# A change to a kernel

A Trainium2 kernel in raw Bass for eight cores. Each change is traced through the code before it is run; then its result is given, and at the end why.

## The inputs

The reference program's inputs, by name, type and shape, before any split over the cores:

~~~text
L0_attn_x: float32 [2, 4096, 2048]
L0_attn_w_dq: float32 [2048, 128]
L0_attn_gamma_q: float32 [128]
L0_attn_w_uq: float32 [128, 2048]
L0_attn_w_dkv: float32 [2048, 192]
L0_attn_gamma_kv: float32 [128]
L0_attn_w_ukv: float32 [128, 1280]
L0_attn_w_o: float32 [4096, 2048]
L0_ffn_w_up: float32 [4096, 2048]
L0_ffn_w_down: float32 [2048, 4096]
~~~

## The kernel

This version passes the check below. Parts that the changes do not touch are left out, as marked.

~~~python
import contextlib
import numpy as np
import ml_dtypes
import concourse.bass as bass
import concourse.mybir as mybir
from concourse.bass_utils import run_bass_kernel_spmd
F32 = mybir.dt.float32
BF16 = mybir.dt.bfloat16
FP16 = mybir.dt.float16
I32 = mybir.dt.int32
I16 = mybir.dt.int16
AF = mybir.ActivationFunctionType
# ... lines 13 to 15 left out
B, S, D = 2, 4096, 2048
H, NKV = 16, 4
# ... lines 18 to 23 left out
P = 128
NCH = 8
OWN = 8
# ... lines 27 to 29 left out
class Counts:
    def __init__(self, at=None):
        self.known = at
        self.at = {}
        self.n = {}
    def up(self, sem, *name, by=1):
        self.n[sem] = self.n.get(sem, 0) + by
# ... lines 37 to 42 left out
    def now(self, sem):
        return self.n.get(sem, 0)
# ... lines 45 to 50 left out
def attention_pairs():
    pairs = []
    for i in range(OWN):
        for g in range(NKV):
# ... lines 55 to 57 left out
            for kt in range(0, 4 * i, 2):
                runs.append(([(kt, 0, 0, 512), (kt + 1, 0, 512, 512)], False))
            for r, (tiles, diag) in enumerate(runs):
                pairs.append(Pair(n, tiles, diag, r == 0, r == len(runs) - 1))
    return pairs
PAIRS = attention_pairs()
# ... lines 64 to 68 left out
    while _at in SUM_AT or PAIRS[_at].diag:
        _at += 1
    SUM_AT[_at] = _k
STREAM = [("x", k) for k in range(32)]
for k in range(16):
    STREAM += [("wo", 2 * k), ("ws", 3 * k), ("wo", 2 * k + 1), ("ws", 3 * k + 1), ("ws", 3 * k + 2)]
# ... lines 75 to 82 stand in the diff
for _p, _it in enumerate(STREAM):
    _s = _p % 5 if _p < N5 else (0, 1, 2, 5)[(_p - N5) % 4]
    SLOT[_it], PRIOR[_it] = _s, _user[_s]
    _uses[_s] += 1
    _user[_s] = _it
    LAND[_it] = 16 * _uses[_s]
RING_END = {s: [it for it in STREAM[:N5] if SLOT[it] == s][-1] for s in (3, 4)}
# ... lines 90 to 94 left out
def _write(c):
    nc = bass.Bass("TRN2", target_bir_lowering=False,
                   detect_race_conditions=False)
    def din(name, shape, dtype=F32):
        return nc.dram_tensor(name, list(shape), dtype,
                              kind="ExternalInput").ap()
    x_pc = din("x_pc", (32, P, D))
    x_own = din("x_own", (OWN * P, D))
# ... lines 103 to 111 left out
    out_own = nc.dram_tensor("out_own", [OWN * P, D], F32,
# ... lines 113 to 118 left out
    with top:
# ... lines 120 to 124 left out
        def at(name, cols, dtype, off, rows=P):
            return nc.alloc_sbuf_tensor_at(name, [rows, cols], dtype, offset=off)
# ... lines 127 to 131 left out
        R_I = region(16384)
        R_S = region(4096)
        Q4 = [at(f"q4_{i}", D, BF16, R_Q + 4096 * i) for i in range(OWN)]
        ring = [at(f"ring{i}", D, F32, R_R + 8192 * i) for i in range(3)]
        ring += [at(f"ring{i + 3}", D, F32, R_Y + 8192 * i) for i in range(2)]
        ring += [at("ring5", D, F32, R_I)]
# ... lines 138 to 165 left out
        ksq = at("ksq", D, BF16, R_I)
        qsq = at("qsq", D, BF16, R_I + 4096)
        wuqf = at("wuqf", D, F32, R_I + 8192)
        wuvf = at("wuvf", 8 * CKV, F32, R_W)
        Wp = [at(f"wp{h}", D, BF16, R_W + 4096 * h) for h in range(H)]
        wob = [at(f"wob{i}", D, BF16, R_I + 4096 * ((i + 2) % 4)) for i in range(4)]
# ... lines 172 to 177 left out
        def dg_of(n):
            return dgE if n < 4 else dg[n % 2]
        hT = at("hT", 32 * 1024, BF16, R_W)
        hTi = at("hTi", 32 * 1024, I16, R_W)
        hmx = at("hmx", 1024, F32, R_I + 8192)
        idenf = at("idenf", P, F32, R_I + 12288)
        y2 = [at(f"y2_{t}", D, F32, R_Y + 8192 * t) for t in range(4)]
        y2 += [at(f"y2_{t + 4}", D, F32, R_Q + 8192 * t) for t in range(4)]
        yt = [at(f"yt{i}", D, F32, R_K + 16384 + 8192 * i) for i in range(2)]
        y1 = y2[0:4] + [yt[t % 2] for t in range(4)]
        xqA = at("xqA", OWN * D, BF16, R_Q)
        xqT = [xqA[:, t * D:(t + 1) * D] for t in range(OWN)]
        xq = [at(f"xq{t}", D, FP16, R_Q + 4096 * t) for t in range(OWN)]
        wq = [at(f"wq{i}", D, BF16, R_K + 4096 * i) for i in range(8)]
        rl = [at(f"rl{i}", 512, F32, R_S + 2048 * i) for i in range(2)]
        def small(name, cols, dtype=F32):
            nbytes = cols * (2 if dtype == BF16 else 4)
            return at(name, cols, dtype, region((nbytes + 31) // 32 * 32))
        constb = small("constb", NCB, BF16)
        iden, selb = constb[:, 0:P], constb[:, 160:292]
        onesb = small("onesb", P, BF16)
        onesf = small("onesf", P)
        wsum = small("wsum", NPC)
        wt = small("wt", 4)
        km = small("km", 8)
        qm = small("qm", 8)
        kmx = small("kmx", 1)
        rt = small("rt", 8)
        bounds_at = region(256)
        ex, negB = at("ex", 32, F32, bounds_at), at("negB", 32, F32, bounds_at + 128)
        iden16 = at("iden16", P, FP16, bounds_at)
        rec = small("rec", 12)
        supv, rsupv, sdnv, rsdnv = small("supv", 1), small("rsupv", 1), small("sdnv", 1), small("rsdnv", 1)
        sq1, sq127, srow2 = small("sq1", OWN), small("sq127", OWN), small("srow2", OWN)
# ... lines 212 to 217 stand in the diff
        assert end[0] <= nc.sbuf_usable_end, end[0] - nc.sbuf_usable_end
        ps = top.enter_context(nc.psum_tensor("ps", [P, 4096], F32))
        psb = ps.bitcast(BF16)
        psh = ps.bitcast(FP16)
        def bank(b):
            return ps[:, b * 512:(b + 1) * 512]
# ... lines 224 to 232 left out
        xres_landed = [sem(f"xres_landed{t}") for t in range(OWN)]
        spilled = [sem(f"x1_spilled{t}") for t in range(4)]
        res_landed = [sem(f"res_landed{t}") for t in range(4)]
        out_stored = sem("out_stored")
        pe1, dve1, act1, pool1 = sem("pe_kv"), sem("dve_kv"), sem("act_kv"), sem("pool_kv")
        pe2, dve2, act2, pool2 = sem("pe_att"), sem("dve_att"), sem("act_att"), sem("pool_att")
        pe3, dve3, act3 = sem("pe_out"), sem("dve_out"), sem("act_out")
        pe4_, dve4_, act4_, pool4_ = sem("ffn_pe"), sem("ffn_dve"), sem("ffn_act"), sem("ffn_pool")
        NCONST = 2 * 16
        FEW, EARLY = 5, 8
        BOUNDS = ((0, FEW), (FEW, OWN))
# ... lines 244 to 249 left out
            return 6 if n < 4 else 7
        SUMS_AT, SPREAD_AT = {}, {}
        for n_ in range(32):
            k_ = LAST_OF[n_] + 2 if n_ >= 4 else EARLY + 3 * n_
            SUMS_AT.setdefault(k_, []).append(n_)
# ... lines 255 to 262 stand in the diff
                        yield q, half
        UP_BANK = ((4, 5, 0, 1), (2, 3, 6, 7))
        TURN_BANK, SCALE_BANK = (5, 3), (4, 6)
        DOWN_BANK = ((5, 0, 1, 2, 3, 7, 4, 5),) + ((0, 1, 2, 6, 3, 7, 4, 5),) * 3
        def consumed(e, item):
# ... lines 268 to 270 left out
            elif kind == "wo":
                e.wait_ge(pool2, c("pool2", "wo", k))
            elif kind == "ws" and k < 48:
                e.wait_ge(dve2, c("dve2", "ws", k))
            elif kind == "ws":
# ... lines 276 to 280 left out
        with nc.Block() as blk:
            @blk.sync
            def _(s):
                sources = {"x": x_pc, "wo": wo_pc, "ws": w_pc, "wf": w_pc}
# ... lines 285 to 289 left out
                def residual(t):
                    s.dma_start(out=y1[t][:], in_=x_own[t * P:(t + 1) * P, :]).then_inc(xres_landed[t], 16)
                s.dma_start(out=wdkvf[:], in_=wdkv_t).then_inc(wdkv_landed, 16)
                s.dma_start(out=wdqf[:], in_=wdq_t).then_inc(wdq_landed, 16)
                for item in STREAM[:N5]:
# ... lines 295 to 298 left out
                    elif item == ("x", 4):
# ... lines 300 to 302 left out
                residual(0)
                residual(1)
                for item in STREAM[N5:N5 + 2]:
                    piece(item)
                s.wait_ge(pe2, c("pe2", "pv", len(PAIRS) - 1))
                s.wait_ge(pe2, c("pe2", "wunit", 63))
                residual(2)
                residual(3)
                for item in STREAM[N5 + 2:N5 + 6]:
                    piece(item)
                residual(4)
# ... lines 314 to 323 stand in the diff
                    landed(p, ("x", n))
                    if n >= 4:
                        p.wait_ge(pe1, c("pe1", "x", n - 4))
                    src = ring[SLOT[("x", n)]]
                    p.tensor_copy(ap3(xo[n % 4], 0, [[512, P], [P, 4], [32, 4], [1, 32]]),
# ... lines 329 to 332 left out
                def ksquare(r):
# ... lines 334 to 337 left out
                    p.tensor_tensor(ksq[:], k_, k_, op=ALU.mult).then_inc(pool1, 1)
                    c.up("pool1", "ksq", r)
                def qsquare(r):
# ... lines 341 to 343 left out
                    p.tensor_tensor(qsq[:], Q4[r][:], Q4[r][:], op=ALU.mult).then_inc(pool1, 1)
# ... lines 345 to 351 left out
                p.tensor_tensor(w3, w3, ap3(constf, 2, [[NCF, P], [0, 8], [1, P]]), op=ALU.mult).then_inc(pool1, 1)
# ... lines 353 to 357 left out
                p.tensor_tensor(ap3(wuvb, 0, [[1024, P], [P, 8], [1, P]]), w3,
                                ap3(gw0, 0, [[8, P], [1, 8], [0, P]]), op=ALU.subtract).then_inc(pool1, 1)
# ... lines 360 to 363 left out
                for n in range(32):
                    landed(p, ("wo", n))
                    if n >= 4:
                        p.wait_ge(pe2, c("pe2", "wunit", 4 * ((n - 4) // 2) + 3))
                    elif n == 2:
                        p.wait_ge(pe1, c("pe1", "qn", NCH - 1))
                    p.tensor_copy(wob[n % 4][:], ring[SLOT[("wo", n)]][:]).then_inc(pool2, 1)
                    c.up("pool2", "wo", n)
                def clip(n):
                    if n >= 8:
                        p.wait_ge(pe4_, c("pe", "w", n - 8))
                    elif n == 4:
                        p.wait_ge(dve3, c("dve3", "xq", 7))
                        p.wait_ge(spilled[2], 16)
                        p.wait_ge(spilled[3], 16)
                    p.wait_ge(dve4_, c("dve", "wint", n))
# ... lines 380 to 391 stand in the diff
            def _(e):
                def main(r, k):
                    at0 = (r % 2) * 1024
                    if r == 0 and k == 0:
                        e.wait_ge(dve1, c("dve1", "wdkv"))
# ... lines 397 to 414 left out
                def turn(r):
# ... lines 416 to 420 left out
                    for j in range(4):
                        e.transpose(bankb(4)[:, j * P:(j + 1) * P], zt[:, (4 * r + j) * P:(4 * r + j + 1) * P], iden)
                    o_ = 2 * ((r % 2) * 1024 + 896)
                    e.transpose(psb[:, o_:o_ + P], cqb[:], iden)
                    for j in range(4):
                        i = e.transpose(psb[64:128, 4 * 1024 + 512 + j * P:4 * 1024 + 512 + (j + 1) * P],
                                        krb[:, j * 64:(j + 1) * 64], iden)
# ... lines 428 to 450 left out
                def qturn(r):
                    e.wait_ge(dve1, c("dve1", "qrope", r))
                    e.wait_ge(act1, c("act1", "uq", r, 2))
                    for h in range(H):
                        i = e.transpose(bankb(5 + h // 8)[:, h % 8 * P:(h % 8 + 1) * P], qtok[:, h * P:(h + 1) * P], iden)
# ... lines 456 to 465 left out
                def qnorm(r):
# ... lines 467 to 469 left out
                    elif r == 6:
# ... lines 471 to 500 left out
                def scores(k):
                    p_ = PAIRS[k]
                    i_, g = p_.n // 4, p_.n % 4
# ... lines 504 to 506 left out
                    elif k == 1:
# ... lines 508 to 512 left out
                    for kt, j, o_, w in p_.tiles:
# ... lines 514 to 518 left out
                        i = e.matmul(ps[:, at0 + o_:at0 + o_ + w], Kf[:, ko:ko + P], rhs, start=True, stop=not p_.diag)
                        if p_.diag:
                            i = e.matmul(ap3(ps, at0 + o_, [[4096, P], [w // 4, 4], [1, 32]]), iden,
                                         ap3(constb, P, [[NCB, P], [0, 4], [1, 32]]), start=False, stop=True)
                    i.then_inc(pe2, 1)
                    c.up("pe2", "s", k)
                def values(k):
                    p_ = PAIRS[k]
                    e.wait_ge(act2, c("act2", "exp", k))
                    if p_.first and p_.n >= 6:
                        e.wait_ge(dve2, c("dve2", "o", p_.n - 2))
                    elif p_.first and p_.n == 5:
                        e.wait_ge(dve1, c("dve1", "qT", 7))
                    elif p_.first and p_.n == 4:
                        e.wait_ge(dve1, c("dve1", "qred", 6))
                    elif p_.first and p_.n >= 1:
                        e.wait_ge(dve2, c("dve2", "o", p_.n - 1))
                    elif p_.first:
                        e.wait_ge(pool1, c("pool1", "z"))
                    ob = slot_bank(p_.n) * 512
                    for a, (kt, j, o_, w) in enumerate(p_.tiles):
                        dst = ap3(ps, ob + 32 * j, [[4096, P], [P, 4], [1, P - 32 * j]]) if j else ps[:, ob:ob + 512]
                        i = e.matmul(dst, zt[:, kt * P:(kt + 1) * P], E[k % 3][:, o_:o_ + w],
                                     start=p_.first and a == 0, stop=p_.last and a == 1)
                    i.then_inc(pe2, 1)
                    c.up("pe2", "pv", k)
                def unit(u):
# ... lines 546 to 556 left out
                    i.then_inc(pe2, 1)
                    c.up("pe2", "wunit", u)
                def sums(n):
# ... lines 560 to 562 left out
                    elif n:
# ... lines 564 to 569 left out
                    i.then_inc(pe2, 1)
                    c.up("pe2", "l", n)
                def spread(n):
                    e.wait_ge(dve2, c("dve2", "dg", n))
                    e.matmul(bank(norm_bank(n)), onesb[:], dg_of(n)[:], start=True, stop=True).then_inc(pe2, 1)
                    c.up("pe2", "bc", n)
# ... lines 576 to 605 left out
                for k in range(EARLY, NP_ + 5):
# ... lines 607 to 612 left out
                    elif k == 25:
# ... lines 614 to 616 left out
                    for n in SPREAD_AT.get(k, ()):
                        spread(n)
                    for n in SUMS_AT.get(k, ()):
# ... lines 620 to 622 left out
                def out(t, k):
                    if t:
                        e.wait_ge(dve3, c("dve3", "y", t - 1, k))
                    elif k == 0:
# ... lines 627 to 634 left out
                def xturn(t):
                    e.wait_ge(dve3, c("dve3", "xq", t))
                    if t:
                        e.wait_ge(dve3, c("dve3", "xT", t - 1))
                        e.wait_ge(act3, c("act3", "xT", t - 1))
                    else:
                        e.wait_ge(dve3, c("dve3", "su"))
                    for half in range(2):
                        for b in range(8):
                            dc = half * 8 + b
                            i = e.transpose(bankh(6 + half)[:, b * P:(b + 1) * P], xq[t][:, dc * P:(dc + 1) * P], iden16[:])
                        i.then_inc(pe3, 1)
                        c.up("pe3", "xT", t, half)
                for t in range(OWN):
                    for k in range(4):
                        out(t, k)
                        if t == 0 and k == 0:
                            e.wait_ge(dve3, c("dve3", "wtu"))
                            e.matmul(bank(7)[:, 0:2], onesf[:], wt[:, 0:2], start=True, stop=True).then_inc(pe3, 1)
# ... lines 654 to 659 stand in the diff
                        e.wait_ge(dve4_, c("dve", "h", ic - 1, b, half))
                    else:
                        e.wait_ge(dve3, c("dve3", "xT", 4 * half + 3))
                        e.wait_ge(act3, c("act3", "xT", 4 * half + 3))
                        if bnk < 4:
                            e.wait_ge(dve3, c("dve3", "y", 7, bnk))
                        elif bnk == 7:
                            e.wait_ge(dve4_, c("dve", "sd"))
                    last = b == 3 and half == 1
                    for k in range(16):
# ... lines 670 to 672 left out
                        i = e.matmul(bank(bnk), wq[n % 8][:, k % 4 * 512 + b * P:k % 4 * 512 + (b + 1) * P],
                                     ap3(xqA, half * 4 * D + k * P, [[OWN * D, P], [D, 4], [1, P]]),
# ... lines 675 to 680 left out
                        elif ic == 7 and k == 8 and (b, half) == (1, 1):
# ... lines 682 to 686 left out
                def turn_largest(half):
                    e.wait_ge(dve4_, c("dve", "hmx", half))
                    e.wait_ge(dve4_, c("dve", "h", 7, 1, half))
                    for j in range(4):
                        i = e.matmul(bank(TURN_BANK[half])[:, j * P:(j + 1) * P],
                                     hmx[:, half * 512 + j * P:half * 512 + (j + 1) * P], idenf[:], start=True, stop=True)
                    i.then_inc(pe4_, 1)
                    c.up("pe", "turn", half)
                def spread_scale(half):
                    e.wait_ge(dve4_, c("dve", "hscale", half))
                    e.wait_ge(dve4_, c("dve", "h", 7, 2 * half, half))
                    for j in range(4):
                        i = e.matmul(bank(SCALE_BANK[half])[:, j * P:(j + 1) * P],
                                     ap3(sc, 24 + 4 * half + j, [[48, P], [0, P]]), idenf[:], start=True, stop=True)
                    i.then_inc(pe4_, 1)
                    c.up("pe", "scale", half)
                def down_first(half):
                    for k in range(32):
# ... lines 705 to 707 left out
                        if k % 2 == 0:
                            e.wait_ge(act4_, c("act", "conv", half, k // 2))
                        for q in range(4 * half, 4 * half + 4):
                            if k == 0:
                                if q == 0:
                                    e.wait_ge(dve4_, c("dve", "turned", 0))
                                elif q == 3:
                                    e.wait_ge(dve4_, c("dve", "h", 7, 0, 1))
                                elif q == 4:
                                    e.wait_ge(dve4_, c("dve", "turned", 1))
                                elif q == 5:
                                    e.wait_ge(dve4_, c("dve", "h", 7, 3, 1))
                                elif q == 6:
                                    e.wait_ge(dve4_, c("dve", "round", 0, 15))
                                elif q == 7:
                                    e.wait_ge(dve4_, c("dve", "y", 0, 0))
# ... lines 724 to 736 left out
                        elif half == 0 and k == 23:
                            spread_scale(1)
                def down(oc, q, half):
                    if half == 0:
                        if oc > 1:
                            e.wait_ge(dve4_, c("dve", "y", oc - 1, q))
                        elif q == 3:
                            e.wait_ge(dve4_, c("dve", "round", 1, 15))
                        else:
                            e.wait_ge(dve4_, c("dve", "y", 0, q + 1 if q < 3 else q))
# ... lines 747 to 757 left out
                    if q < 7:
                        i.then_inc(pe4_, 1)
                        c.up("pe")
                    c.at[("pe", "down", oc, q, half)] = c.now("pe")
                for ic in range(8):
# ... lines 763 to 771 stand in the diff
                                e.wait_ge(act3, c("act3", "xT", 7))
                                e.matmul(bank(7)[:, 0:2], onesf[:], wt[:, 2:4], start=True, stop=True).then_inc(pe4_, 1)
                                c.up("pe", "sd")
                down_first(0)
                down_first(1)
# ... lines 777 to 780 left out
            def _(v):
# ... lines 782 to 791 left out
                done1(v.tensor_scalar(wukb[:], constf[:, 130:386], constf[:, 0:1], None, op0=ALU.mult))
                def wuq_scaled():
                    v.wait_ge(wuq_landed, 16)
                    done1(v.tensor_scalar(wuqb[:], wuqf[:], constf[:, 1:2], None, op0=ALU.mult))
                def norm(r):
# ... lines 797 to 814 left out
                    for odd in range(2):
                        here = ap3(ps, at0 + P + odd, [[4096, P], [512, 2], [192, 2], [2, 32]])
                        done1(v.tensor_tensor(ap3(kt1, odd, half), here,
                                              ap3(rk, 0, [[256, P], [64, 2], [32, 2], [1, 32]]), op=ALU.mult))
                        done1(v.tensor_tensor(ap3(kt2, 1 - odd, half), here,
                                              ap3(rk, 128, [[256, P], [64, 2], [32, 2], [1, 32]]), op=ALU.mult))
# ... lines 821 to 823 left out
                    for odd in range(2):
                        these = [[256, P], [2, P]]
                        done1(v.tensor_tensor(ap3(krb, odd, these), ap3(kt1, odd, these), ap3(kt2, odd, these),
                                              op=ALU.add if odd else ALU.subtract), *(("krope", r) if odd else ()))
# ... lines 828 to 830 left out
                    for k, o_ in enumerate(spots):
                        dst = zt[:, (4 * r + k) * P:(4 * r + k + 1) * P] if k < 4 else cqb[:]
                        done1(v.tensor_scalar(dst, ps[:, o_:o_ + P], mvA[:, 2 * k:2 * k + 1], mvA[:, 2 * k + 1:2 * k + 2],
                                              op0=ALU.subtract, op1=ALU.mult), *(("z", r) if k == 4 else ()))
# ... lines 835 to 845 left out
                def qrope(r):
                    v.wait_ge(pe1, c("pe1", "uq", r))
                    C_ = ap3(constf, 386 + r * 64, [[NCF, P], [0, H], [1, 32]])
                    done1(v.tensor_tensor(ap3(qt1, 0, [[512, P], [32, H], [1, 32]]),
                                          ap3(ps, 7 * 512, [[4096, P], [32, H], [1, 32]]), C_, op=ALU.mult))
                    for odd in range(2):
                        done1(v.tensor_tensor(ap3(qt2, odd, [[512, P], [32, H], [2, 16]]),
                                              ap3(ps, 7 * 512 + 1 - odd, [[4096, P], [32, H], [2, 16]]),
                                              ap3(constf, 386 + r * 64 + 32 + odd, [[NCF, P], [0, H], [2, 16]]), op=ALU.mult))
# ... lines 855 to 869 left out
                def bound_of(b):
# ... lines 871 to 874 left out
                    done1(v.tensor_scalar(rt[0:4, lo:hi], qm[0:4, lo:hi], kmx[0:4, 0:1], None, op0=ALU.mult), "kq2", b)
                def bound_rows(b):
                    lo, hi = BOUNDS[b]
                    v.wait_ge(act1, c("act1", "root", b))
                    done1(v.tensor_tensor(ap3(ex, 4 * lo, [[32, 4], [4, hi - lo], [1, 4]]),
                                          ap3(rt, lo, [[8, 4], [1, hi - lo], [0, 4]]),
                                          ap3(constb, 0, [[NCB, 4], [0, hi - lo], [1, 4]]), op=ALU.mult), "bound", b)
                def bound_spread(b):
                    lo, hi = BOUNDS[b]
                    v.wait_ge(pe1, c("pe1", "bound", b))
                    done1(v.tensor_scalar(negB[:, 4 * lo:4 * hi], bank(BOUND_BANK[b])[:, 4 * lo:4 * hi], -CSC, None,
                                          op0=ALU.mult), "negB", b)
# ... lines 887 to 908 left out
                def unnormed(n):
                    v.wait_ge(pe2, c("pe2", "pv", LAST_OF[n]))
                    if n >= 6:
                        v.wait_ge(pe2, c("pe2", "l", n - 2))
                        v.wait_ge(dve2, c("dve2", "ot", n - 2))
                    done2(v.tensor_copy(ob_of(n)[:], bank(slot_bank(n))), "o", n)
                def weigh(n):
                    r0 = n % 2 * 4 if n >= 4 else 8
                    last = n - 2 if n >= 6 else n - 1
                    v.wait_ge(pe2, c("pe2", "l", n))
# ... lines 919 to 922 left out
                    if n not in (0, 4, 5):
                        v.wait_ge(pe2, c("pe2", "bc", last))
                    done2(v.tensor_tensor(ap3(dg_of(n), 0, [[512, P], [P, 4], [1, P]]),
                                          ap3(constb, 0, [[NCB, P], [0, 4], [1, P]]),
                                          ap3(rec, r0, [[12, P], [1, 4], [0, P]]), op=ALU.mult), "dg", n)
                def normed(n):
                    v.wait_ge(pe2, c("pe2", "bc", n))
                    v.wait_ge(dve2, c("dve2", "o", n))
                    done2(v.tensor_tensor(Q4[n // 4][:, n % 4 * 512:(n % 4 + 1) * 512], ob_of(n)[:], bank(norm_bank(n)),
                                          op=ALU.mult), "ot", n)
                def wunit(u):
                    v.wait_ge(pe2, c("pe2", "wunit", u))
# ... lines 935 to 949 left out
                for k in range(EARLY, len(PAIRS) + 5):
# ... lines 951 to 953 left out
                    elif k == 24:
                        bound_rows(1)
                    elif k == 27:
# ... lines 957 to 959 left out
                    for n in SPREAD_AT.get(k, ()):
                        normed(n)
                    for n in SUMS_AT.get(k, ()):
                        weigh(n)
                    if k - 1 in UNIT_AT:
                        wunit(UNIT_AT[k - 1])
                    if k in SUM_AT:
                        wsums(SUM_AT[k])
                def done3(ins, *name):
                    ins.then_inc(dve3, 1)
                    c.up("dve3", *name)
                def own3():
                    v.wait_ge(dve3, c.now("dve3"))
                def done(ins, *name):
                    ins.then_inc(dve4_, 1)
                    c.up("dve", *name)
                def scale(out, k, dn, own):
# ... lines 977 to 980 left out
                def wint(n):
                    landed(v, ("wf", n))
                    s_ = SLOT[("wf", n)]
                    done(v.tensor_scalar(ringi[s_][:], ring[s_][:], (rsupv if n < 32 else rsdnv)[:], None, op0=ALU.mult),
                         "wint", n)
                def wmean(which, s, rs, dn, own, *name):
                    dn(v.tensor_scalar(s[:], bank(7)[:, 0:1], 1.0 / float(IFF * D), float(EPS), op0=ALU.mult, op1=ALU.max))
# ... lines 988 to 990 left out
                def xcopy(t):
                    v.wait_ge(pe3, c("pe3", "xT", t, 0))
                    done3(v.tensor_scalar(xqT[t][:, 0:1024], bankh(6), 1536.0, None, op0=ALU.subtract), "xT", t)
                v.wait_ge(dve2, c.now("dve2"))
                done3(v.memset(wt[:], 0.0))
                done3(v.memset(dn1536[:], -1536.0))
                v.wait_ge(act2, c("act2", "exp", len(PAIRS) - 1))
                done3(v.tensor_copy(iden16[:], iden), "iden16")
                v.wait_ge(pe2, c("pe2", "wunit", 63))
                done3(v.tensor_copy(idenf[:], iden))
                done3(v.memset(hmx[:], 0.0))
                own3()
                done3(v.tensor_reduce(wt[:, 0:1], wsum[:, 0:32], axis=AX.X, op=ALU.add), "wtu")
# ... lines 1004 to 1009 stand in the diff
                        own3()
                        done3(v.bn_stats(bst1[:, t * 24 + k * 6:t * 24 + k * 6 + 6], cols))
                        if t == 0 and k == 1:
                            v.wait_ge(pe3, c("pe3", "su"))
                            wmean("su", supv, rsupv, done3, own3, "su")
                        if k == 1 and t >= 2:
                            xcopy(t - 2)
                    own3()
                    m_, r_ = mv1[:, 2 * t:2 * t + 1], mv1[:, 2 * t + 1:2 * t + 2]
                    done3(v.bn_aggr(mv1[:, 2 * t:2 * t + 2], bst1[:, t * 24:t * 24 + 24]))
                    own3()
                    done3(v.tensor_scalar(r_, r_, float(EPS), None, op0=ALU.add), "var", t)
                    v.wait_ge(act3, c("act3", "rstd", t))
                    done3(v.tensor_scalar(y1[t][:], y1[t][:], m_, r_, op0=ALU.subtract, op1=ALU.mult), "x1", t)
                    own3()
                    done3(v.tensor_reduce(sc[:, 32 + t:33 + t], y1[t][:], axis=AX.X, op=ALU.max, apply_absolute_value=True))
                    own3()
                    scale(sc[:, 32 + t:33 + t], t, done3, own3)
                    done3(v.tensor_scalar(sc[:, 16 + t:17 + t], sc[:, 16 + t:17 + t], 127.0, None, op0=ALU.mult))
                    own3()
# ... lines 1030 to 1037 stand in the diff
                done3(v.tensor_scalar(sq127[:], sq1[:], 127.0, None, op0=ALU.mult))
                v.wait_ge(act3, c("act3", "ws", 63))
                done3(v.tensor_reduce(wt[:, 2:3], wsum[:, 32:64], axis=AX.X, op=ALU.add), "wtd")
                own3()
                def own():
                    v.wait_ge(dve4_, c.now("dve"))
                def square(ic, b, half):
                    v.wait_ge(act4_, c("act", "relu", ic, b, half))
                    bnk = bank(UP_BANK[half][b])
                    so_far = hmx[:, half * 512:(half + 1) * 512]
                    if ic or b:
                        v.wait_ge(dve4_, c("dve", "hmx", ic, b - 1, half) if b else c("dve", "hmx", ic - 1, 3, half))
                    done(v.tensor_tensor(so_far, bnk, so_far, op=ALU.max), "hmx", ic, b, half)
                    if (ic, b) == (7, 3):
                        c.at[("dve", "hmx", half)] = c.now("dve")
                    k = (ic * 4 + b) * 1024 + half * 512
                    done(v.tensor_tensor(hT[:, k:k + 512], bnk, rl[(half * 4 + b) % 2][:], op=ALU.mult), "h", ic, b, half)
                def factors(half):
                    rows = slice(4 * half, 4 * half + 4)
                    big, step, factor = (sc[:, o_ + 4 * half:o_ + 4 * half + 4] for o_ in (40, 8, 24))
                    v.wait_ge(pe4_, c("pe", "turn", half))
                    done(v.tensor_reduce(big, ap3(ps, TURN_BANK[half] * 512, [[4096, P], [P, 4], [1, P]]), axis=AX.X, op=ALU.max),
                         "turned", half)
                    own()
                    done(v.tensor_tensor(step, big, big, op=ALU.mult))
                    own()
                    done(v.tensor_tensor(step, step, sq1[:, rows], op=ALU.mult))
                    own()
                    done(v.tensor_scalar(step, step, float(EPS), None, op0=ALU.max))
                    own()
                    done(v.reciprocal(factor, step))
                    own()
                    done(v.tensor_tensor(factor, factor, sq127[:, rows], op=ALU.mult), "hscale", half)
                    done(v.tensor_scalar(srow2[:, rows], step, sdnv[:], 1.0 / 127.0, op0=ALU.mult, op1=ALU.mult))
                def hround(half, k):
                    if k == 0:
                        v.wait_ge(pe4_, c("pe", "scale", half))
# ... lines 1075 to 1077 left out
                    done(v.tensor_tensor(ap3(hTi, at0, spot), ap3(hT, at0, spot),
                                         ap3(ps, SCALE_BANK[half] * 512, [[4096, P], [0, 2], [1, 512]]), op=ALU.mult),
                         "round", half, k)
                def down(oc, q):
                    v.wait_ge(pe4_, c("pe", "down", oc, q, 1))
                    if oc == 0 and q >= 4:
                        v.wait_ge(res_landed[q - 4], 16)
                    cols = y2[q][:, oc * 512:(oc + 1) * 512]
                    done(v.scalar_tensor_tensor(cols, bank(DOWN_BANK[oc][q]), srow2[:, q:q + 1], cols, op0=ALU.mult, op1=ALU.add),
# ... lines 1087 to 1093 stand in the diff
                for ic in range(8):
                    for j in range(8):
                        for n in wint_at.get((ic, j), ()):
                            wint(n)
# ... lines 1098 to 1106 stand in the diff
                            wmean("sd", sdnv, rsdnv, done, own, "sd")
                        elif (ic, j) == (7, 4):
                            hround(0, 0)
                        elif (ic, j) == (7, 5):
                            hround(0, 1)
                            hround(0, 2)
                        elif (ic, j) == (7, 6):
                            hround(0, 3)
                            wint(37)
                for k in range(4, 16):
                    hround(0, k)
                    if k == 5:
                        wint(38)
                    elif k == 7:
                        wint(39)
                    elif k == 9:
# ... lines 1123 to 1128 left out
                for k in range(9, 16):
                    if k < 13:
                        wint(31 + k)
# ... lines 1132 to 1134 left out
                for oc in range(4):
                    for q in range(OWN):
                        if oc or q >= 4:
                            down(oc, q)
                        for n in wint_after.get((oc, q), ()):
                            wint(n)
                        if oc == 3:
                            own()
                            done(v.bn_aggr(mv[:, q * 2:q * 2 + 2], bst[:, q * 24:q * 24 + 24]))
                            own()
                            done(v.tensor_scalar(mv[:, q * 2 + 1:q * 2 + 2], mv[:, q * 2 + 1:q * 2 + 2], float(EPS), None,
# ... lines 1146 to 1153 stand in the diff
                    ins.then_inc(act1, 1)
                    c.up("act1", *name)
                def table(r):
                    if r >= 2:
                        a.wait_ge(dve1, c("dve1", "krope", r - 2))
                    a.dma_start(out=rkt[r % 2][:], in_=ropeK[r]).then_inc(rk_landed[r % 2], 16)
# ... lines 1160 to 1163 left out
                def rstd(r):
# ... lines 1165 to 1168 left out
                    done1(a.activation(var, var, AF.Exp, scale=-0.5), "rstd", r)
# ... lines 1170 to 1197 left out
                def root(b):
# ... lines 1199 to 1202 left out
                    done1(a.activation(rt[0:4, lo:hi], rt[0:4, lo:hi], AF.Exp, scale=0.5), "root", b)
# ... lines 1204 to 1218 left out
                def exps(k):
                    p_ = PAIRS[k]
                    if p_.first and p_.n in (0, 4 * FEW):
                        a.wait_ge(dve1, c("dve1", "negB", 1 if p_.n else 0))
                    a.wait_ge(pe2, c("pe2", "s", k))
                    if k >= 3:
                        a.wait_ge(pe2, c("pe2", "pv", k - 3))
                    at0 = 1536 if k < EARLY and k % 2 else k % 2 * 1024
                    a.activation(E[k % 3][:, 0:p_.width], ps[:, at0:at0 + p_.width], AF.Exp, scale=CSC,
                                 bias=negB[:, p_.n:p_.n + 1]).then_inc(act2, 1)
# ... lines 1229 to 1244 left out
                def done3(ins, *name):
                    ins.then_inc(act3, 1)
                    c.up("act3", *name)
                def wsums(k):
                    item = ("ws", k)
                    landed(a, item)
                    done3(a.activation(ring[SLOT[item]][:], ring[SLOT[item]][:], AF.Abs, accum_out=wsum[:, k:k + 1]), "ws", k)
# ... lines 1252 to 1263 stand in the diff
                    a.wait_ge(act3, c.now("act3"))
                    done3(a.activation(r_, r_, AF.Exp, scale=-0.5), "rstd", t)
                    for k in rest.get(t, ()):
                        wsums(k)
                    if t >= 4:
                        a.wait_ge(dve3, c("dve3", "x1", t))
                        a.dma_start(out=x1_dram[(t - 4) * P:(t - 3) * P, :], in_=y1[t][:]).then_inc(spilled[t - 4], 16)
                def done(ins, *name):
                    ins.then_inc(act4_, 1)
                    c.up("act", *name)
                def relu(ic, b, half):
                    k = half * 4 + b
                    a.wait_ge(pe4_, c("pe", "up", ic, b, half))
                    if k >= 2 or ic:
                        a.wait_ge(dve4_, c("dve", "h", ic if k >= 2 else ic - 1, (k - 2) % 4, (k - 2) % 8 // 4))
                    done(a.activation(rl[k % 2][:], bank(UP_BANK[half][b]), AF.Relu), "relu", ic, b, half)
                def hconvert(half, k):
                    a.wait_ge(dve4_, c("dve", "round", half, k))
                    at0 = k * 2048 + half * 512
                    spot = [[32 * 1024, P], [1024, 2], [1, 512]]
                    done(a.activation(ap3(hT, at0, spot), ap3(hTi, at0, spot), AF.Copy), "conv", half, k)
                def reload(t):
                    a.wait_ge(pe4_, c("pe", "up", 7, 3, t // 2))
                    a.wait_ge(spilled[t], 16)
                    a.dma_start(out=y2[4 + t][:], in_=x1_dram[t * P:(t + 1) * P, :]).then_inc(res_landed[t], 16)
# ... lines 1289 to 1297 stand in the diff
                            reload(1)
                        elif (ic, j) == (7, 5):
                            hconvert(0, 0)
                            hconvert(0, 1)
                        elif (ic, j) == (7, 6):
# ... lines 1303 to 1306 left out
                    for k in range(0 if half else 3, 16):
                        hconvert(half, k)
                for q in range(OWN):
                    var = mv[:, q * 2 + 1:q * 2 + 2]
                    a.wait_ge(dve4_, c("dve", "mv", q))
# ... lines 1312 to 1317 stand in the diff
def _host_inputs(inputs, core):
    s, cc = core // 4, core % 4
    xs = np.asarray(inputs["L0_attn_x"], dtype=np.float32)[s]
    w_dq = np.asarray(inputs["L0_attn_w_dq"], dtype=np.float32)
    w_dkv = np.asarray(inputs["L0_attn_w_dkv"], dtype=np.float32)
# ... lines 1323 to 1335 left out
    cols = np.concatenate([96 * np.arange(H)[:, None] + 32 * k + np.arange(32)[None, :] for k in range(3)]
# ... lines 1337 to 1353 left out
    tq = np.stack([Cq[own], Sq[own]]).reshape(2, OWN, P, QR).transpose(2, 1, 0, 3).reshape(P, OWN * 64)
# ... lines 1355 to 1358 left out
    return {
        "x_pc": x_pc,
        "x_own": np.ascontiguousarray(xs[own]),
        "wdq_t": np.ascontiguousarray(w_dq.reshape(16, P, CQ).transpose(1, 0, 2).reshape(P, 16 * CQ)),
        "wdkv_t": np.ascontiguousarray(w_dkv.reshape(16, P, CKV + KR).transpose(1, 0, 2).reshape(P, 16 * (CKV + KR))),
        "wuq_p": np.ascontiguousarray(w_uq[:, cols]),
# ... lines 1365 to 1373 left out
def kernel(**inputs):
# ... lines 1375 to 1378 left out
    for c in range(8):
        s, cc = c // 4, c % 4
        out[s][_own_rows(cc)] = np.asarray(res.results[c]["out_own"])
    return out
~~~

## The check

Each version is built for the chip and then run in the instruction-level simulator with its race detector on. The run must end, and the outputs must be finite and agree with the reference within bounds. A version can fail by a data race, a semaphore race, a deadlock, NaN or inf, wrong values, a read of memory that it has not written, or a refusal by the build. The simulator fills memory that was never written with NaN and refuses most reads of bytes that still belong to an earlier tile. The race detector takes semaphore waits and drains, with what follows from them, as order. Queue order serves between TensorE's matmuls and transposes, except in the row-tile case below; on another engine it does not order a compute instruction's write after an earlier compute instruction's read, whatever the distance. It also counts as data races, when nothing orders them, two engines on one PSUM bank and 32-partition quadrant, reads included; two matmuls from different row tiles of one tiling mode into one bank and quadrant; and two Pool instructions in which different Q7 cores both read or both write the same 16 partitions, the cores being counted from each operand's start partition. A wait on an engine's compute instruction covers its earlier compute instructions. Most reads of SBUF or PSUM bytes last written under another tensor's name are refused, padding included.

## Change 1, to the kernel above

~~~diff
--- before.py
+++ after.py
@@ -75,8 +75,8 @@
 N5 = len(STREAM)
 for k in range(48, 64):
     STREAM.append(("ws", k))
-    if k in (53, 56, 59, 62):
-        STREAM.append(("wf", (k - 53) // 3))
+    if k in (51, 54, 57, 60):
+        STREAM.append(("wf", (k - 51) // 3))
 STREAM += [("wf", k) for k in range(4, NPC)]
 SLOT, LAND, PRIOR = {}, {}, {}
 _uses, _user = [0] * 6, [None] * 6
@@ -212,6 +212,7 @@
         dn1536 = small("dn1536", 1)
         sc = small("sc", 48)
         mv = small("mv", OWN * 2)
+        off7 = small("off7", 1)
         mv1 = small("mv1", OWN * 2)
         bst = small("bst", OWN * 24)
         bst1 = bst
@@ -255,8 +256,9 @@
             SPREAD_AT.setdefault(k_ + 2, []).append(n_)
         def order(oc):
             if oc == 3:
-                for p_ in range(4):
+                for p_ in range(3):
                     yield from ((2 * p_, 0), (2 * p_ + 1, 0), (2 * p_, 1), (2 * p_ + 1, 1))
+                yield from ((6, 0), (6, 1), (7, 0), (7, 1))
             else:
                 for half in range(2):
                     for q in range(OWN):
@@ -314,10 +316,14 @@
                 residual(5)
                 for item in STREAM[N5 + 6:]:
                     piece(item)
-                for t in range(OWN):
+                for t in range(OWN - 1):
                     s.wait_ge(dve4_, c("dve", "out", t))
                     s.dma_start(out=out_own[t * P:(t + 1) * P, :], in_=y2[t][:]).then_inc(out_stored, 16)
-                s.wait_ge(out_stored, 16 * OWN)
+                for k in range(2):
+                    s.wait_ge(dve4_, c("dve", "out7", k))
+                    s.dma_start(out=out_own[7 * P:8 * P, k * 512:(k + 1) * 512], in_=y2[7][:, k * 512:(k + 1) * 512]
+                                ).then_inc(out_stored, 16)
+                s.wait_ge(out_stored, 16 * (OWN + 3))
             @blk.gpsimd
             def _(p):
                 for n in range(32):
@@ -380,12 +386,12 @@
                     p.tensor_scalar(wq[n % 8][:], ringi[SLOT[("wf", n)]][:], 1.0, -1.0,
                                     op0=ALU.min, op1=ALU.max).then_inc(pool4_, 1)
                     c.up("pool", "wq", n)
-                for t in range(2, 6):
-                    clip(t - 2)
-                    if t >= 4:
-                        p.wait_ge(spilled[t - 4], 16)
-                        p.dma_start(out=y1[t + 2][:], in_=x_own[(t + 2) * P:(t + 3) * P, :]
-                                    ).then_inc(xres_landed[t + 2], 16)
+                for n in range(4):
+                    clip(n)
+                for t in range(4, 6):
+                    p.wait_ge(spilled[t - 4], 16)
+                    p.dma_start(out=y1[t + 2][:], in_=x_own[(t + 2) * P:(t + 3) * P, :]
+                                ).then_inc(xres_landed[t + 2], 16)
                 for n in range(4, NPC):
                     clip(n)
             @blk.tensor
@@ -654,6 +660,8 @@
                             c.up("pe3", "su")
                         if k == 0 and t >= 2:
                             xturn(t - 2)
+                        elif k == 2 and t == 7:
+                            xturn(6)
                 def up(ic, b, half):
                     bnk = UP_BANK[half][b]
                     if ic:
@@ -763,9 +771,7 @@
                     for half in range(2):
                         for b in range(4):
                             up(ic, b, half)
-                            if ic == 0 and half == 0 and b == 0:
-                                xturn(6)
-                            elif ic == 0 and half == 0 and b == 2:
+                            if ic == 0 and half == 0 and b == 2:
                                 xturn(7)
                             elif ic == 0 and half == 1 and b == 1:
                                 e.wait_ge(dve3, c("dve3", "wtd"))
@@ -1004,6 +1010,8 @@
                 for t in range(OWN):
                     for k in range(4):
                         cols = y1[t][:, k * 512:(k + 1) * 512]
+                        if t == 7 and k == 3:
+                            xcopy(6)
                         v.wait_ge(pe3, c("pe3", "out", t, k))
                         v.wait_ge(xres_landed[t], 16)
                         done3(v.tensor_tensor(cols, bank(k), cols, op=ALU.add), "y", t, k)
@@ -1030,8 +1038,8 @@
                     done3(v.tensor_scalar(xq[t][:], y1[t][:], sc[:, 16 + t:17 + t], 1536.0, op0=ALU.mult, op1=ALU.add),
                           "xq", t)
                     done3(v.tensor_scalar(sq1[:, t:t + 1], sc[:, t:t + 1], supv[:], 1.0 / 127.0, op0=ALU.mult, op1=ALU.mult))
-                    for n in {2: (0,), 3: (1,), 4: (2,), 5: (3,)}.get(t, ()):
-                        wint(n)
+                    if 1 <= t <= 6:
+                        wint(t - 1)
                 own3()
                 done3(v.tensor_tensor(sq1[:], sq1[:], sq1[:], op=ALU.mult))
                 own3()
@@ -1087,7 +1095,7 @@
                          "y", oc, q)
                     own()
                     done(v.bn_stats(bst[:, q * 24 + oc * 6:q * 24 + oc * 6 + 6], cols))
-                wint_at = {(0, 0): (4, 5), (0, 1): (6,), (0, 2): (7,), (7, 0): (32, 33), (7, 1): (34,), (7, 2): (35,), (7, 3): (36,)}
+                wint_at = {(0, 1): (6,), (0, 3): (7,), (7, 0): (32, 33), (7, 1): (34,), (7, 2): (35,), (7, 3): (36,)}
                 for ic in range(1, 7):
                     for k in range(4):
                         wint_at[ic, 2 * k] = (4 * (ic + 1) + k,)
@@ -1098,9 +1106,7 @@
                         if (ic, j) == (7, 4):
                             factors(0)
                         square(ic, j % 4, j // 4)
-                        if ic == 0 and j == 0:
-                            xcopy(6)
-                        elif ic == 0 and j == 2:
+                        if ic == 0 and j == 2:
                             xcopy(7)
                         elif ic == 0 and j == 5:
                             v.wait_ge(pe4_, c("pe", "sd"))
@@ -1146,8 +1152,12 @@
                                                  op0=ALU.add), "mv", q)
                             v.wait_ge(act4_, c("act", "rstd", q))
                             own()
-                            done(v.tensor_scalar(y2[q][:], y2[q][:], mv[:, q * 2:q * 2 + 1], mv[:, q * 2 + 1:q * 2 + 2],
-                                                 op0=ALU.subtract, op1=ALU.mult), "out", q)
+                            if q == 7:
+                                done(v.tensor_scalar(off7[:], mv[:, 14:15], mv[:, 15:16], -1.0, op0=ALU.mult, op1=ALU.mult), "off7")
+                            for k in range(2 if q == 7 else 1):
+                                cols = y2[q][:, k * 512:(k + 1) * 512] if q == 7 else y2[q][:]
+                                done(v.tensor_scalar(cols, cols, mv[:, q * 2:q * 2 + 1], mv[:, q * 2 + 1:q * 2 + 2],
+                                                     op0=ALU.subtract, op1=ALU.mult), *(("out7", k) if q == 7 else ("out", q)))
             @blk.scalar
             def _(a):
                 def done1(ins, *name):
@@ -1252,12 +1262,14 @@
                 def xcopy(t):
                     a.wait_ge(pe3, c("pe3", "xT", t, 1))
                     done3(a.activation(xqT[t][:, 1024:2048], bankh(7), AF.Identity, bias=dn1536[:]), "xT", t)
-                rest = {-1: (48, 49), 0: (50, 51, 52), 1: (53, 54), 2: (55,), 3: (56, 57), 4: (58, 59), 5: (60, 61, 62), 6: (63,)}
+                rest = {-1: (48, 49), 0: (50, 51, 52), 1: (53, 54), 2: (55, 56, 57), 3: (58, 59, 60), 4: (61, 62, 63)}
                 for k in rest[-1]:
                     wsums(k)
                 for t in range(OWN):
                     if t >= 2:
                         xcopy(t - 2)
+                    if t == 7:
+                        xcopy(6)
                     r_ = mv1[:, 2 * t + 1:2 * t + 2]
                     a.wait_ge(dve3, c("dve3", "var", t))
                     done3(a.activation(r_, r_, AF.Ln))
@@ -1289,9 +1301,7 @@
                 for ic in range(8):
                     for j in range(8):
                         relu(ic, j % 4, j // 4)
-                        if ic == 0 and j == 0:
-                            xcopy(6)
-                        elif ic == 0 and j == 2:
+                        if ic == 0 and j == 2:
                             xcopy(7)
                         elif (ic, j) == (7, 4):
                             reload(0)
@@ -1312,6 +1322,14 @@
                     done(a.activation(var, var, AF.Ln))
                     a.wait_ge(act4_, c.now("act"))
                     done(a.activation(var, var, AF.Exp, scale=-0.5), "rstd", q)
+                a.wait_ge(dve4_, c("dve", "off7"))
+                for k in range(2, 4):
+                    cols = y2[7][:, k * 512:(k + 1) * 512]
+                    done(a.activation(cols, cols, AF.Identity, scale=mv[:, 15:16], bias=off7[:]), "out7", k)
+                for k in range(2, 4):
+                    a.wait_ge(act4_, c("act", "out7", k))
+                    a.dma_start(out=out_own[7 * P:8 * P, k * 512:(k + 1) * 512], in_=y2[7][:, k * 512:(k + 1) * 512]
+                                ).then_inc(out_stored, 16)
     return nc
 def _own_rows(cc):
     return (512 * np.arange(OWN)[:, None] + 4 * np.arange(P)[None, :] + cc).reshape(-1)
~~~

### Trace

1. Hunks, in order.
- STREAM: ("wf",0..3) follow ws 51, 54, 57, 60; slots 0, 1, 2, 5 rotate from N5.
- `off7`: one new [P,1] fp32 tile.
- `order(3)`: the last two row blocks become (6,0),(6,1),(7,0),(7,1).
- Sync stores: tile 7 leaves in quarters; final count is `16 * (OWN + 3)`.
- Pool: `clip(0..3)` first, then the residual DMAs into `y1[6]` and `y1[7]`, each behind `spilled[0]` or `spilled[1]`.
- PE: `xturn(6)` moves to t 7, k 2 (banks 6 and 7); its call in the up loop goes.
- DVE: `xcopy(6)` comes before y(7,3); `wint(t-1)` runs at t 1..6; `wint_at` shrinks; the up-loop `xcopy(6)` goes.
- DVE tail: `off7`, then half of tile 7.
- ACT: `rest` is redistributed, `xcopy(6)` moves to t 7, and the tail does the other half of tile 7 with two stores.

2. Stream slots. From N5, index 0..3 are ws48..51 in slots 0, 1, 2, 5; index 4 is wf0 in slot 0; 5..7 are ws52..54; 8 is wf1; 12 is wf2; 16 is wf3; 19 is ws63; 20 is wf4. So slot 0 carries ws48, wf0, wf1, wf2, wf3, wf4, each waiting for the one before it to be consumed. Does this block?
- wf0 needs ws48, which ACT takes in `rest[-1]`.
- wf1 needs clip(0), hence wint(0) at the end of DVE t 1. ACT needs ws55 (index 9) only after rstd 2, and `var` 2 comes after wint(0).
- wf2 (index 12) needs wint(1), DVE t 2; ws58 is taken after rstd 3. wf3 (index 16) needs wint(2), DVE t 3; ws61 is taken after rstd 4.
- wf4 needs clip(3), from wint(3) at t 4; wint(4) is at t 5. wf5 sits in slot 1 behind ws61, taken at ACT t 4; wint(5) is at t 6.

Every wait points backward, so there is no cycle here. The first trip of slot 5 is still ws51 at index 3, behind the same `pv` and `wunit` waits.

3. Does the earlier wint(0) read its scale too soon? `wmean("su", ...)` runs at t 0, k 1 and `rsupv` is read at t 1, after several `own3()` waits. Ordered.

4. Pool's new residual order. `y1 = y2[0:4] + [yt[t % 2] for t in range(4)]`, so `y1[4]` and `y1[6]` are yt0, and `y1[5]` and `y1[7]` are yt1. The DMA into `y1[6]` must come after every reader of `y1[4]`, the last of them the ACT spill, the DVE abs-max reduce and the DVE `xq[4]` line, `v.tensor_scalar(xq[t][:], y1[t][:], ...)`.
- The spill read is covered by `p.wait_ge(spilled[0], 16)`.
- For the DVE reads, Pool has run clip(3), whose `p.wait_ge(dve4_, c("dve", "wint", n))` names wint(3). With `if 1 <= t <= 6: wint(t - 1)`, wint(3) is issued at t 4, after xq 4. A wait on it covers xq 4, so tile 6 is ordered.

5. Same question for `y1[7]` over `y1[5]`, Pool t 5. The statements are `p.wait_ge(spilled[1], 16)` and then the DMA. What does spilled[1] imply? ACT issues that spill after `a.wait_ge(dve3, c("dve3", "x1", t))` with t 5. On DVE, x1 5 is the normalising tensor_scalar; behind it come the tensor_reduce over `y1[5][:]`, the `scale` steps and the `xq[5]` read of all of `y1[5]`. Nothing in the spill waits on them.

Does an earlier Pool wait reach them? The last clip is clip(3), and wint(3) is at t 4. The next wint, wint(4) at t 5, follows xq 5, but only clip(4) waits on it, and clip(4) comes after the DMA. spilled[0] stems from x1 4, earlier still. Sync and PE give Pool no wait here.

The old text had `clip(t - 2)` immediately before: clip(3) at t 5, with wint(3) placed at DVE t 5 by `{..., 5: (3,)}`, after xq 5. That was the order now lost.

So the DMA write of 8192 bytes per partition into yt1 (R_K + 24576 to 32768) is unordered with DVE's reduce and `xq[5]` reads of the same bytes. No semaphore path joins them, whatever the timing; on an unlucky schedule xq 5 would also quantise fresh x_own rows. This is a write-after-read data race.

6. xturn(6) at t 7, k 2: it waits for xq 6 and for xT 5 on DVE and ACT. DVE does xcopy(5) at t 7, k 1, needing only out(7,1) before it. DVE's xcopy(6) precedes its wait for out(7,3), and PE issues xturn(6) before out(7,3). ACT's xcopy(6) follows xcopy(5) and precedes its `var` 7 wait. No cycle. Banks 6 and 7 are held until both xT 5 copies are done, so there is no bank overlap.

7. The removed up-loop copies: `up` with half 1 waits on xT 7 from both engines, which covers xT 6. For half 0 the wait is xT 3. xturn(7) still waits on both xT 6 copies.

8. Tail. `off7` is written before ACT's `a.wait_ge(dve4_, c("dve", "off7"))`; its operands mv 14 and 15 follow the rstd 7 wait and `own()`. DVE writes columns 0..1023 and ACT 1024..2047, disjoint. Earlier DVE writes of `y2[7]` precede off7. A [P,1] scale and bias on an ACTIVATE are legal, as the Trainium skill's ScalarE page says of per-partition pointer operands. Stores: 7 + 2 + 2 = 11 = OWN + 3; only the total is waited on, so two issuing queues are harmless.

9. `order(3)`: the increments for q 7 stand partly in lines 747 to 757, left out, so the new finish order cannot be closed fully. `down(3, 7, 0)` waits on y(2,7), already earlier.

10. Weighing. The unordered DMA into yt1 against DVE's reads of `y1[5]` holds on every schedule, since no wait joins them, and it arises before the feed-forward part begins. The left-out q 7 lines come later and are only an open point. The forecast is a data race reported on yt1 between Pool's tile-7 residual DMA and DVE's tile-5 reads.

Verdict before the run: it fails with a data race (chance of passing: 5 in 100).

### Result

The version failed with a data race.

~~~text
RaceCondition: Single-core race (core 0)
WRITE(yt1_140) without proper synchronization with prior op READ(yt1_140) which is DVE instruction #626, but this WRITE is only synchronized with DVE instructions through #621. The current op is SDMA packets on SWDGE queue 0 (qPoolDynamic) engines 0,1,2,3,4,5,6,7,8,9,10,11,12,13,14,15 (#1 on engine 0).
Prior Instruction I-9445 : DVE TensorScalarPtr out=[dt.float16@xq5_147_set:[[2048, 128], [1, 2048]]] in=[dt.float32@yt1_140_set:[[2048, 128], [1, 2048]], dt.float32@sc_181_set+21:[[48, 128], [1, 1]], 1536] op0=AluOpType.mult reverse0=False op1=AluOpType.add reverse1=False apply_transpose=False is_tensor_scalar_addr=False is_scalar_tensor_tensor=False is_tensor_tensor_scan=False negate_second_output=False  update:S[dve_out]++1
Current Instruction I-852 :  PL DMACopy out=[dt.float32@yt1_140_set:[[2048, 128], [1, 2048]]] in=[dt.float32@x_own_set+1835008:[[2048, 128], [1, 2048]]] queue=qPoolDynamic mode=Copy oob_is_err=True cce_op=AluOpType.bypass single_packet=False ant_dge_precooked=False  update:S[xres_landed7]+=16
~~~

## Trying a fix

Step 5 found this fault: I-852, Pool's DMA into yt1 with `xres_landed7`, is ordered only through DVE #621, likely x1 5 behind `spilled[1]`, while #626, I-9445, is the `xq5` read. Repair must make Pool wait for xq 5; step 4 clears tile 6.

~~~diff
--- before.py
+++ after.py
@@ -390,4 +390,5 @@
                     clip(n)
                 for t in range(4, 6):
+                    p.wait_ge(dve3, c("dve3", "xq", t))
                     p.wait_ge(spilled[t - 4], 16)
                     p.dma_start(out=y1[t + 2][:], in_=x_own[(t + 2) * P:(t + 3) * P, :]
~~~

The wait on xq t covers the DVE reduce and the xq read of the tile, and `spilled` still covers the ACT-issued spill. DVE reaches xq 5 needing only clips 0 to 3, which Pool has already issued, and the residual of tile 5 from the sync queue, so no cycle arises. At t 4 the wait is redundant. The remaining risk is a second fault hidden by the first, chiefly in the left-out q 7 lines of `down` under the new order. Chance of passing: 85 in 100.

The patched version passed the check.

The pass confirms that the wait on xq closes the race and opens no deadlock in the simulator; the patched version was not run on a chip. It cures the fault. At t 4 the wait repeats order that clip(3) gave; tile 7's refill gives up an early start before xq 5. "needing only clips 0 to 3" is false: up to xq 5 DVE needs clips 0 to 2, with wf3 behind wf2 in slot 0, and also waits on PE and ACT.

## Why change 1 failed

The rule, in the stated check, is that only semaphore waits and drains, with what follows from them, order a DMA's write after an earlier read by a compute engine. Before the change `clip(t - 2)` supplied that order as a side effect of where `wint(3)` stood. A chip could be harmed too (not run): the code has no wait between that DMA and the read, so `xq[5]` could take x_own rows.

The trace in hindsight. The forecast was right. Step 5 decided it, and the message bears it out. Step 9 left lines unread and said so; step 3 leans on left-out lines inside `wmean`. In step 6, "needing only out(7,1) before it" is too narrow: `xcopy(5)` also waits for half 0 of `xturn(5)`, and the tile-7 additions before it wait for `xres_landed[7]`. Neither wait depends on `xturn(6)`, so the step's finding of no cycle stands. The failing run ends at the race, settles step 2 only in part and settles nothing about steps 6, 8 and 9. The patched version leaves the code of those steps alone and passes, which answers them for the simulator. No second fault showed.

To carry over. When a refill of a shared buffer is moved past other waits, list every reader of the old contents and check that a remaining wait reaches the last one on each engine; besides its own read, a completed spill covers, of the compute engines' reads, only those that the waits and drains of its issuing engine had covered before its start.
